# A change to a kernel

A Trainium2 kernel in raw Bass. Each change is traced through the code before it is run; then its result is given, and at the end why.

## The inputs

From the reference program:

~~~python
kernel_name = 'mk_vit_tower_d2_tok_img1024_r4_d17c4e'
~~~

The reference program's inputs, by name, type and shape:

~~~text
x: float32 [16, 3, 96, 96]
L0_tok_W: float32 [256, 768]
L0_tok_b: float32 [256]
L0_tok_cls_token: float32 [1, 1, 256]
L0_tok_pos_embed: float32 [1, 37, 256]
L0_attn_W_kv: float32 [256, 64]
L0_attn_g_kv: float32 [64]
L0_attn_W_kdec: float32 [64, 256]
L0_attn_W_vdec: float32 [64, 256]
L0_attn_W_q: float32 [256, 128]
L0_attn_W_qdec: float32 [128, 256]
L0_attn_W_krope: float32 [256, 512]
L0_attn_W_qrope: float32 [128, 512]
L0_attn_W_o: float32 [256, 256]
L0_ffn_shared_up: float32 [1, 256, 1024]
L0_ffn_shared_down: float32 [1, 1024, 256]
L0_ffn_routed_up: float32 [8, 256, 1024]
L0_ffn_routed_down: float32 [8, 1024, 256]
L0_ffn_router_w: float32 [256, 8]
L1_attn_w_in: float32 [256, 256]
L1_attn_w_x: float32 [256, 96]
L1_attn_w_dt: float32 [64, 256]
L1_attn_b_dt: float32 [256]
L1_attn_A_log: float32 [256, 16]
L1_attn_Dp: float32 [256]
L1_ffn_gate_weight: float32 [64, 256]
L1_ffn_e_bias: float32 [64]
L1_ffn_w1: float32 [64, 128, 256]
L1_ffn_w2: float32 [64, 256, 128]
L1_ffn_w3: float32 [64, 128, 256]
L1_ffn_shared_gate: float32 [256, 256]
L1_ffn_shared_up: float32 [256, 256]
L1_ffn_shared_down: float32 [256, 256]
~~~

## The kernel

This version passes the check below. Parts that the changes do not touch are left out, as marked.

~~~python
from contextlib import ExitStack
import numpy as np
import concourse.bass as bass
from concourse import mybir
F32 = mybir.dt.float32
BF16 = mybir.dt.bfloat16
ALU = mybir.AluOpType
ACT = mybir.ActivationFunctionType
AX = mybir.AxisListType
P = 128
B = 16
T = 37
NT = B * T
NTILE = -(-NT // P)
ROWS = [min(P, NT - P * t) for t in range(NTILE)]
NPAD = NTILE * P
HALF = NT // 2
D = 256
KP = 768 // P
LN_EPS = 1e-5
RMS_EPS = 1e-6
NH, HD, RD = 16, 16, 32
R_KV, R_Q = 64, 128
# ... lines 24 to 26 left out
GROUPS = [(g * GR, min(GR, NT - g * GR)) for g in range(-(-NT // GR))]
NG = len(GROUPS)
# ... lines 29 to 46 left out
NS = 16
R_DT = 64
# ... lines 49 to 68 left out
def vit_tower(nc, A, out):
    ctx = ExitStack()
    with ctx:
# ... lines 72 to 75 left out
        PS = ctx.enter_context(nc.psum_tensor("PS", [P, 8, 512], F32))
        h = sb("h", [P, NTILE, D])
        xn = sb("xn", [P, NTILE, D])
        xT = sb("xT", [P, 2, NPAD])
        stats = sb("stats", [P, NTILE, 6])
        mv = sb("mv", [P, NTILE, 2])
        std = sb("std", [P, NTILE])
        rstd = sb("rstd", [P, NTILE])
# ... lines 84 to 88 left out
        before = sb("before", [P, 8, 8])
# ... lines 90 to 97 left out
        w_x = sb("w_x", [P, 2, R_DT + 2 * NS])
        w_dt = sb("w_dt", [R_DT, D])
        b_dt = sb("b_dt", [P, 2])
        w_inT = sb("w_inT", [P, 2, D])
        sel_f = sb("sel_f", [NS, 2, P])
        BC = 48
        dtlow_w = sb("dtlow_w", [R_DT, D])
        dt_w = sb("dt_w", [P, 2, D])
        bc_w = sb("bc_w", [P, 2, BC])
# ... lines 107 to 148 left out
        ssq = sb("ssq", [P, NTILE])
        rms = sb("rms", [P, NTILE])
# ... lines 151 to 153 left out
        (hT0, xe, xeT, yT, ysb, yg, hTi) = views((P, (FT0, NT)), (HS, (SLOTS0, 2 * D)), (P, (SLOTS0, 2, TS)), (P, (2, TS)),
                                            (HS, (SLOTS0, 2 * D)), (P, (K0, NTILE, D)),
                                                 (P, (FT0, SLOTS0 * TS)))
# ... lines 157 to 176 left out
        gate_k = sb("gate_k", [P, K0, NTILE])
# ... lines 178 to 245 left out
        scan_in = sem("scan_in")
# ... lines 247 to 249 left out
        var_ready = sem("var_ready")
        std_ready = sem("std_ready")
        xn_ready = sem("xn_ready")
        xT_mm = sem("xT_mm")
        xT_lo = sem("xT_lo")
        xT_hi = sem("xT_hi")
# ... lines 256 to 269 left out
        dve_zeroed = sem("dve_zeroed")
# ... lines 271 to 274 left out
        yg_in = [[sem(f"yg_in{k}_{t}") for t in range(NTILE)] for k in range(K0)]
# ... lines 276 to 281 left out
        dtw_mm, dtw_ready = sem("dtw_mm"), sem("dtw_ready")
# ... lines 283 to 313 left out
            else:
                eng.wait_ge(hc_ready, sum(k not in BY_POOL for k in range(n + 1)))
        def out_bank(x, grp):
# ... lines 317 to 322 stand in the diff
        ROWS_IN = 16 * NTILE
        @block.sync
        def _(sp):
# ... lines 326 to 343 left out
            for dst, name in ((w_in[:, :, :], "w_in"), (w_x[:, :, :], "w_x"), (w_dt[:, :], "w_dt"),
                              (b_dt[:, :], "b_dt"), (a_log[:, :, :], "a_log"), (d_p[:, :], "d_p"),
                              (sel[:, :, :], "sel"), (w_inT[:, :, :], "w_inT"), (sel_f[:, :, :], "sel_f")):
                sp.dma_start(dst, A[name]).then_inc(scan_in, 16)
# ... lines 348 to 360 left out
            for t in range(NTILE):
                sp.wait_ge(xn_ready, NTILE + t + 1)
                sp.dma_start(xrow[t * P:t * P + ROWS[t], :], xn[0:ROWS[t], t, :]).then_inc(xg_in, 16)
# ... lines 364 to 389 left out
            for t in range(NTILE):
                sp.wait_ge(xn_ready, 3 * NTILE + t + 1)
                sp.dma_start(xg[t * P:t * P + ROWS[t], 0:D], xn[0:ROWS[t], t, :]).then_inc(xg_in, 16)
# ... lines 393 to 413 left out
            sp.dma_start(xg[4 * P:NT, D:XGW], gates1[0:ROWS[4], 4, :]).then_inc(xg_in, 16)
# ... lines 415 to 426 left out
            for t in range(NTILE):
                if t == 0:
                    sp.wait_ge(acc_added, 3)
# ... lines 430 to 436 stand in the diff
        @block.gpsimd
        def _(pool):
            nc.gpsimd.memset(vpad[:, :, :, :], 0.0).then_inc(pool_zeroed, 1)
            nc.gpsimd.memset(zeros[:, :], 0.0).then_inc(pool_zeroed, 1)
            for k in range(7):
# ... lines 442 to 444 left out
                nc.gpsimd.tensor_tensor(qk[:, u % 2, m, 0, :], r[:, 0, :], r[:, 1, :], ALU.subtract)
                nc.gpsimd.tensor_tensor(qk[:, u % 2, m, 1, :], r[:, 2, :], r[:, 3, :], ALU.add).then_inc(rope_done, 1)
            for u in range(2 * NG):
# ... lines 448 to 450 left out
                nc.gpsimd.tensor_tensor(prob[0:rows, u % PROBS, :, 0:rows], prob[0:rows, u % PROBS, :, 0:rows],
                                        rsum[0:rows, g % 2, 8 * x:8 * x + 8].unsqueeze(2).broadcast_to([rows, 8, rows]),
                                        ALU.mult).then_inc(p_ready, 1)
# ... lines 454 to 462 left out
            for t in range(NTILE):
                for k in range(K0):
                    nc.gpsimd.indirect_dma_start(
                        rows_by_expert, bass.IndirectOffsetOnAxis(ap=slots[0:ROWS[t], k, t:t + 1], axis=0),
                        xn[0:ROWS[t], t, :], None).then_inc(sorted_out, 16)
# ... lines 468 to 480 left out
            def fetch(k):
                for t in range(NTILE):
                    nc.gpsimd.indirect_dma_start(
                        yg[0:ROWS[t], k, t, :], None, rows_by_expert,
                        bass.IndirectOffsetOnAxis(ap=slots[0:ROWS[t], k, t:t + 1], axis=0)).then_inc(yg_in[k][t], 16)
# ... lines 486 to 500 left out
            nc.gpsimd.tensor_tensor(rest[32:32 + NS, :], cT, c3[0:NS, :], ALU.subtract).then_inc(c_rest, 1)
            pool.wait_ge(c_part, 2)
            nc.gpsimd.tensor_tensor(rest[64:64 + NS, :], rest[32:32 + NS, :], c3[32:32 + NS, :], ALU.subtract).then_inc(c_rest, 1)
            pool.wait_ge(inp_part, 1)
            pool.wait_ge(c_rest, 2)
            nc.gpsimd.tensor_tensor(rest[32:32 + NS, :], inpT, inp3[0:NS, :], ALU.subtract).then_inc(inp_rest, 1)
            pool.wait_ge(c_part, 3)
            pool.wait_ge(inp_part, 2)
            nc.gpsimd.tensor_tensor(rest[64:64 + NS, :], rest[32:32 + NS, :], inp3[32:32 + NS, :], ALU.subtract).then_inc(inp_rest, 1)
            pool.wait_ge(inp_rest, 2)
            for n in range(NS):
                pool.wait_ge(cb_ready, n + 1)
                if n in BY_POOL:
                    pool.wait_ge(scanned, 2 * n + 1)
                    pool.wait_ge(hc_used, n - 2)
                    nc.gpsimd.tensor_tensor(hc[:, n % 3, :], hs[:, n % 2, 0, :], cb_sb[:, n % 2, :],
                                            ALU.mult).then_inc(hcg_ready, 1)
# ... lines 518 to 523 left out
                nc.gpsimd.tensor_tensor(hc[:, 3 + n % 3, :], hs[:, n % 2, 1, :], cb_sb[:, n % 2, :],
                                        ALU.mult).then_inc(hcp_ready, 1)
# ... lines 526 to 555 left out
            for q in range(2):
# ... lines 557 to 559 left out
                pool.dma_start(acc_sb[0:ROWS[4], q, 4, :], acc[q][4 * P:NT, :]).then_inc(acc_in, 16)
# ... lines 561 to 563 left out
        def _(act):
            steps = [0]
            def link(ins):
                steps[0] += 1
# ... lines 568 to 577 stand in the diff
                nc.scalar.activation(kvsq[:, t, :], PS[:, KV_BANK[t], 0:R_KV], ACT.Square,
                                     accum_out=ssq[:, t:t + 1]).then_inc(sq_rms_ready, 1)
            act.wait_ge(sq_rms_ready, NTILE)
            nc.scalar.activation(rms[:, :], ssq[:, :], ACT.Sqrt, bias=RMS_EPS, scale=1.0 / R_KV).then_inc(sq_rms_ready, 1)
            act.wait_ge(rrms_qc_ready, 1)
            for t in range(NTILE):
                nc.scalar.activation(kvrow[:, t, :], PS[:, KV_BANK[t], 0:R_KV], ACT.Copy,
                                     scale=rrms[:, t:t + 1]).then_inc(kvrow_kvn_ready, 1)
            act.wait_ge(kvq_mm, NTILE + 2)
            nc.scalar.activation(kvn, PS[0:R_KV, 4:6, :].rearrange("p b n -> p (b n)")[:, 0:NT], ACT.Copy,
                                 scale=g_kv[:, 0:1]).then_inc(kvrow_kvn_ready, 1)
            act.wait_ge(pool_zeroed, 1)
            def v_of(i, g0, n, rows):
                src = PS[0:rows, 4 + i, (g0 % 2) * D:(g0 % 2 + n) * D].rearrange("p (g q r j d) -> p r (g q) j d", g=n, q=2, r=2, j=4)
                dst = vpad[0:rows, g0:g0 + n].rearrange("p g (q r j) c -> p r (g q) j c", q=2, r=2, j=4)
                for r in range(2):
                    last = nc.scalar.copy(dst[:, r, :, :, HD * r:HD * (r + 1)], src[:, r])
                return last
            def keep_v(i):
                act.wait_ge(v_mm, i + 1)
                if i < NG // 2 - 1:
# ... lines 599 to 603 left out
            def exps_of_heads(g):
# ... lines 605 to 608 left out
                for j in range(2):
                    act.wait_ge(max_ready, 2 * g + j + 1)
                    for i in range(4 * j, 4 * j + 4):
                        last = nc.scalar.activation(prob[0:rows, (2 * g) % PROBS, i, 0:rows],
                                                    PS[0:rows, j, (i % 4) * GR:(i % 4) * GR + rows], ACT.Exp,
                                                    bias=mx[0:rows, i:i + 1],
# ... lines 615 to 621 left out
            def keep_transposed(u):
# ... lines 623 to 626 left out
                for q in range(2):
                    k = 2 * u + q
                    act.wait_ge(pt_mm, k + 1)
                    nc.scalar.copy(probT[0:rows, u % 4, 4 * q:4 * q + 4, 0:rows],
                                   PS[0:rows, 4 + k % 2, 0:4 * GR].rearrange("p (c n) -> p c n", c=4)[:, :, 0:rows]).then_inc(pt_ready, 1)
            def keep_output(g):
                c0, rows = GROUPS[g]
                act.wait_ge(pv_mm, g + 1)
                nc.scalar.copy(OT[:, :, c0:c0 + rows],
                               PS[:, 7, 0:2 * GR].rearrange("p (m n) -> p m n", m=2)[:, :, 0:rows]).then_inc(o_ready, 1)
            for g in range(NG):
# ... lines 638 to 640 left out
                    keep_v(2)
                if g >= 2:
                    keep_output(g - 2)
# ... lines 644 to 649 stand in the diff
            keep_output(NG - 1)
            layernorm(1)
            act.wait_ge(route0_step, 1)
# ... lines 653 to 666 left out
                                             PS[:, z, 0:2 * width].rearrange("p (f n) -> p f n", f=2), ACT.Gelu).then_inc(gelu_done, 1)
            with act.Fori(0, big) as i:
                gelus(i, TS)
# ... lines 670 to 685 stand in the diff
            for c in range(2):
                act.wait_ge(dt_mm, c + 1)
                nc.scalar.activation(spa[:, c, :].rearrange("p (b n) -> p b n", b=2), PS[:, 4 + 2 * c:6 + 2 * c, 0:HALF], ACT.Abs,
                                     bias=b_dt[:, c:c + 1]).then_inc(sp_abs, 1)
            for c in range(2):
                act.wait_ge(sp_abs, c + 1)
                nc.scalar.activation(spa[:, c, :], spa[:, c, :], ACT.Exp, scale=-1.0).then_inc(spexp_ready, 1)
            act.wait_ge(spexp_ready, 2)
            for c in range(2):
                nc.scalar.activation(spa[:, c, :], spa[:, c, :], ACT.Ln, bias=1.0).then_inc(sp_ln, 1)
            act.wait_ge(bc_mm, 1)
            nc.scalar.copy(bT.rearrange("p (b n) -> p b n", b=2), PS[0:NS, 4:6, 0:HALF]).then_inc(b_ready, 1)
            nc.scalar.copy(cT.rearrange("p (b n) -> p b n", b=2), PS[32:32 + NS, 4:6, 0:HALF]).then_inc(c_ready, 1)
            act.wait_ge(c_ready, 1)
            nc.scalar.copy(c3[0:NS, :], cT).then_inc(c_part, 1)
            act.wait_ge(a_ready, 1)
            act.wait_ge(ring_ready, 1)
            for n in range(NS):
                for c in range(2):
# ... lines 705 to 709 left out
                    nc.scalar.activation(barA[:, k % BA, :].rearrange("p (b t) -> p b t", b=B)[:, :, 1:T],
                                         dt[:, c, :].rearrange("p (b t) -> p b t", b=B)[:, :, 1:T], ACT.Exp,
                                         scale=a_neg[:, c, n:n + 1]).then_inc(barA_ready, 1)
                if n == 0:
                    act.wait_ge(c_rest, 1)
                    nc.scalar.copy(c3[32:32 + NS, :], rest[32:32 + NS, :]).then_inc(c_part, 1)
                    act.wait_ge(inp_ready, 1)
                    nc.scalar.copy(inp3[0:NS, :], inpT).then_inc(inp_part, 1)
                    act.wait_ge(c_rest, 2)
                    nc.scalar.copy(c3[64:64 + NS, :], rest[64:64 + NS, :]).then_inc(c_part, 1)
                if n == 1:
                    act.wait_ge(inp_rest, 1)
                    nc.scalar.copy(inp3[32:32 + NS, :], rest[32:32 + NS, :]).then_inc(inp_part, 1)
# ... lines 723 to 726 left out
                nc.scalar.copy(cb_sb[:, n % 2, :], PS[:, 5:7, :].rearrange("p b n -> p (b n)")[:, 0:NT]).then_inc(cb_ready, 1)
                if n == 1:
                    act.wait_ge(inp_rest, 2)
                    nc.scalar.copy(inp3[64:64 + NS, :], rest[64:64 + NS, :]).then_inc(inp_part, 1)
            layernorm(3)
# ... lines 732 to 738 left out
            def keep_items(hh, q):
                act.wait_ge(t_mm, hh * 2 + (q + 1))
                nc.scalar.copy(xeT1[:, q, :], PS[:, 6 + q, 0:2 * MC]).then_inc(xeT1_ready, 1)
# ... lines 742 to 747 left out
            with act.Fori(0, mixed) as i:
                for s in range(2):
# ... lines 750 to 757 left out
                    for q in range(2):
                        act.wait_ge(sy_mm, hh * 2 + (GROUP + q + 1))
                        act.wait_ge(acc_done[q], hh * 16 + 16 * ZEROED)
                        nc.scalar.activation(ysp[:, q, :], PS[:, 6 + q, 0:D], ACT.Copy,
                                             scale=gate_cur[:, q:q + 1]).then_inc(ysp_ready, 1)
# ... lines 763 to 766 left out
        def _(dve):
            steps = [0]
            def step(ins):
                steps[0] += 1
                ins.then_inc(dve_step, 1)
            def settle():
                dve.wait_ge(dve_step, steps[0])
# ... lines 774 to 793 stand in the diff
                step(nc.vector.tensor_tensor(cmp_gt[:, :, :, :], sj, se, ALU.is_gt))
                link(nc.vector.tensor_tensor(cmp_eq[:, :, :, :], sj, se, ALU.is_equal))
                link(nc.vector.tensor_tensor(cmp_eq[:, :, :, :].rearrange("p t e j -> p t (e j)"),
                                             cmp_eq[:, :, :, :].rearrange("p t e j -> p t (e j)"),
                                             before[:, :, :].rearrange("p e j -> p (e j)").unsqueeze(1).broadcast_to([P, NTILE, 64]),
                                             ALU.mult))
                link(nc.vector.tensor_tensor(cmp_gt[:, :, :, :], cmp_gt[:, :, :, :], cmp_eq[:, :, :, :], ALU.add))
                link(nc.vector.tensor_reduce(rank[:, :, :], cmp_gt[:, :, :, :], AX.X, ALU.add))
            nc.vector.memset(zerosb[:, :], 0.0).then_inc(dve_zeroed, 1)
            nc.vector.memset(bc_w[:, :, :], 0.0).then_inc(dve_zeroed, 1)
            step(nc.vector.memset(inp3[:, :], 0.0))
            step(nc.vector.memset(c3[:, :], 0.0))
            link(nc.vector.memset(h[:, NTILE - 1, :], 0.0))
            dve.wait_ge(pos_in, 48)
# ... lines 808 to 818 stand in the diff
            settle()
            nc.vector.reciprocal(rrms[:, :], rms[:, :]).then_inc(rrms_qc_ready, 1)
            dve.wait_ge(kvq_mm, NTILE + 1)
# ... lines 822 to 824 left out
            def rope_product(k, j, bank, tab):
                return nc.vector.tensor_tensor(
                    rope_buffer(k)[:, j, :].rearrange("p (n b t) -> p n b t", n=2, t=T),
                    PS[:, bank:bank + 2, 0:HALF].rearrange("p n (b t) -> p n b t", t=T),
                    (ropet if k % 4 >= 2 else ropeq)[:, tab, :].unsqueeze(1).unsqueeze(1).broadcast_to([P, 2, 8, T]), ALU.mult)
# ... lines 830 to 848 left out
            nc.vector.tensor_tensor(qk[:, 1, 3, 0, :], r[:, 0, :], r[:, 1, :], ALU.subtract)
# ... lines 850 to 866 left out
            def invert_sums(u):
# ... lines 868 to 875 left out
                nc.vector.reciprocal(rs, rs).then_inc(sums_ready, 1)
            def add_attention(t):
                dve.wait_ge(wo_mm, t + 1)
                nc.vector.tensor_tensor(h[0:ROWS[t], t, :], PS[0:ROWS[t], WO_BANK[t], 0:D], h[0:ROWS[t], t, :],
# ... lines 880 to 894 stand in the diff
                return v[:, :].unsqueeze(2).broadcast_to([P, NTILE, n])
            link(nc.vector.tensor_reduce(r5[:, :], logits, AX.X, ALU.max))
            nc.vector.tensor_tensor(lg0[:, :, :], logits, over_e(r5), ALU.subtract).then_inc(route0_step, 1)
            dve.wait_ge(r0_exp, 1)
            link(nc.vector.tensor_reduce(r5[:, :], lg0[:, :, :], AX.X, ALU.add))
            link(nc.vector.reciprocal(r5[:, :], r5[:, :]))
            link(nc.vector.tensor_tensor(p0[:, :, :], lg0[:, :, :], over_e(r5), ALU.mult))
            dve.wait_ge(route_in, 10 * 16)
            rank_of(p0[:, :, :])
            nc.vector.scalar_tensor_tensor(chosen0b[:, :, :], rank[:, :, :], float(K0), over_e(validb), ALU.is_lt,
                                           ALU.mult).then_inc(route0_step, 1)
            for tiles in EARLY:
                a, b = tiles[0], tiles[-1] + 1
                nc.vector.tensor_tensor(h[:, a:b, :], h[:, a:b, :], xn[:, a:b, :], ALU.add).then_inc(y_taken, 1)
            step(nc.vector.tensor_tensor(h[:, LATE[0]:NTILE, :], h[:, LATE[0]:NTILE, :], xn[:, LATE[0]:NTILE, :], ALU.add))
# ... lines 910 to 918 left out
            link(nc.vector.tensor_tensor(nitems2[:, :, :], sized[:, :, :],
                                         nitems[:, :].unsqueeze(1).broadcast_to([P, 2, 8]), ALU.mult))
            flat_upto = upto_items[:, :, :].rearrange("p s e -> p (s e)")
            flat_items = nitems2[:, :, :].rearrange("p s e -> p (s e)")
            link(nc.vector.tensor_tensor_scan(flat_upto, ones16[:, :], flat_items, 0.0, ALU.mult, ALU.add))
            link(nc.vector.tensor_tensor(first_slot[:, :, :], upto_items[:, :, :], nitems2[:, :, :], ALU.subtract))
# ... lines 925 to 927 left out
            link(nc.vector.tensor_scalar(first_row[:, :, :], first_slot[:, :, :], float(TS), 1.0, ALU.mult, ALU.add))
            step(nc.vector.tensor_reduce(counts[:, 0:2], place2[:, :, :], AX.X, ALU.add))
            link(nc.vector.tensor_tensor(first_row[:, :, :], first_row[:, :, :], sized[:, :, :], ALU.mult))
# ... lines 931 to 933 left out
            link(nc.vector.tensor_tensor(slot_of[:, :, :], slot_of[:, :, :], chosen0b[:, :, :], ALU.mult))
            for t in range(NTILE):
                step(nc.vector.max(slots8[:, t, :], slot_of[:, t, :]))
            settle()
# ... lines 938 to 940 left out
            for s in range(SLOTS0):
                step(nc.vector.scalar_tensor_tensor(in_reach[:, s, :, :], two, float(TS * (s + 1)), two, ALU.is_le, ALU.mult))
# ... lines 943 to 979 left out
            link(nc.vector.scalar_tensor_tensor(last_first[:, :], flat_items[0:1, :], 0.0,
                                                     first_slot[0:1, :, :].rearrange("p s e -> p (s e)"), ALU.is_gt, ALU.mult))
# ... lines 982 to 986 left out
            for k in range(K0):
                link(nc.vector.tensor_tensor(rank[:, :, :], slot_of[:, :, :],
                                             slots8[:, :, k:k + 1].broadcast_to([P, NTILE, 8]), ALU.is_equal))
                link(nc.vector.tensor_tensor(rank[:, :, :], rank[:, :, :], p0[:, :, :], ALU.mult))
                link(nc.vector.tensor_reduce(gate_k[:, k, :], rank[:, :, :], AX.X, ALU.add))
# ... lines 992 to 999 left out
            for grp, tiles in enumerate(EARLY):
                dve.wait_ge(y_mm, grp + 1)
                for t in tiles:
                    last = nc.vector.tensor_tensor(h[0:ROWS[t], t, :], PS[0:ROWS[t], 4 + grp, (t % 2) * D:(t % 2 + 1) * D],
                                                   h[0:ROWS[t], t, :], ALU.add)
                last.then_inc(y_taken, 1)
            def keep_sums(i, width):
                for s in range(SLOTS0):
# ... lines 1008 to 1014 left out
                    for j, n in enumerate(PART[width]):
# ... lines 1016 to 1021 left out
            dve.wait_ge(y_taken, 2 * NE)
            def add_late(t):
# ... lines 1024 to 1041 stand in the diff
            for c in range(2):
                dve.wait_ge(sp_abs, c + 1)
                nc.vector.tensor_scalar(spb[:, c, :].rearrange("p (b n) -> p b n", b=2), PS[:, 4 + 2 * c:6 + 2 * c, 0:HALF],
                                        b_dt[:, c:c + 1], 0.0, ALU.add, ALU.max).then_inc(sp_taken, 1)
            dve.wait_ge(sp_taken, 2)
            nc.vector.tensor_scalar(spb, spb, DT_MAX - DT_MIN, DT_MIN, ALU.mult, ALU.add).then_inc(sp_max, 1)
# ... lines 1048 to 1051 left out
            for c in range(2):
                dve.wait_ge(sp_ln, c + 1)
                nc.vector.scalar_tensor_tensor(dt[:, c, :], spa[:, c, :], DT_MAX - DT_MIN, spb[:, c, :], ALU.mult,
# ... lines 1055 to 1057 left out
                nc.vector.tensor_tensor(dtu[:, c, :], dt[:, c, :], u[:, c, :], ALU.mult).then_inc(dtu_ready, 1)
            for c in range(2):
                last = nc.vector.tensor_scalar(du[:, c, :], u[:, c, :], d_p[:, c:c + 1], None, ALU.mult)
# ... lines 1061 to 1063 left out
            nc.vector.tensor_tensor(inpT.rearrange("p (b n) -> p b n", b=2), PS[0:NS, 6:8, 0:HALF],
                                    bT.rearrange("p (b n) -> p b n", b=2), ALU.mult).then_inc(inp_ready, 1)
            IB = PS[:, 3:5, :].rearrange("p b n -> p (b n)")[:, 0:NT]
            for n in range(NS):
                dve.wait_ge(ib_mm, n + 1)
                for c in range(2):
# ... lines 1070 to 1075 left out
                    nc.vector.tensor_tensor_scan(hs[:, n % 2, c, :], barA[:, k % BA, :], IB, 0.0, ALU.mult, ALU.add).then_inc(scanned, 1)
                if n not in BY_POOL:
                    dve.wait_ge(cb_ready, n + 1)
                    dve.wait_ge(scanned, 2 * n + 1)
# ... lines 1080 to 1091 stand in the diff
                    nc.vector.tensor_tensor(hT1[:, slot, n * HALF:(n + 1) * HALF], silu_g[:, n, :], PS[:, 2 * n + 1, 0:HALF],
                                            ALU.mult).then_inc(hT_ready, 1)
            def add_output(x, gate, grps=(0, 1, 2)):
                for grp in grps:
# ... lines 1096 to 1098 left out
                    for t in tiles:
                        y = PS[0:ROWS[t], out_bank(x, grp), (t % 2) * D:(t % 2 + 1) * D]
                        if gate is None:
                            last = nc.vector.tensor_tensor(h[0:ROWS[t], t, :], y, h[0:ROWS[t], t, :], ALU.add)
                        else:
                            last = nc.vector.scalar_tensor_tensor(h[0:ROWS[t], t, :], y, gate(t), h[0:ROWS[t], t, :],
                                                                  ALU.mult, ALU.add)
# ... lines 1106 to 1115 left out
            settle()
# ... lines 1117 to 1120 left out
            link(nc.vector.tensor_tensor(tmp[:, :, :].rearrange("p t (g e) -> p (t g) e", g=NGRP),
                                         sfc[:, :, :].rearrange("p t (g e) -> p (t g) e", g=NGRP),
                                         gscore[:, :, :].rearrange("p t g -> p (t g)").unsqueeze(2).broadcast_to([P, NTILE * NGRP, 8]),
                                         ALU.mult))
            for t in range(NTILE):
                step(nc.vector.max(top8[:, t, :], tmp[:, t, :]))
            settle()
            for t in range(NTILE):
                step(nc.vector.match_replace(tmp[:, t, :], top8[:, t, :], tmp[:, t, :], REMOVED))
            settle()
            link(nc.vector.tensor_scalar(chosen[:, :, :], tmp[:, :, :], REMOVED, None, ALU.is_equal))
            nc.vector.tensor_copy(chosenb[:, :, :], chosen[:, :, :]).then_inc(choice_ready, 1)
            step(nc.vector.tensor_tensor(scores[:, :, :], scores[:, :, :], chosen[:, :, :], ALU.mult))
# ... lines 1134 to 1137 left out
            link(nc.vector.tensor_tensor(active[:, 1:2], active[:, 1:2], active[:, 0:1], ALU.subtract))
# ... lines 1139 to 1142 left out
            nc.vector.tensor_scalar(onehot[:, ND1:NLIST], place[:, :], upto_n[:, 1:2], active[:, 1:2], ALU.is_equal,
                                    ALU.mult).then_inc(route1_step, 1)
# ... lines 1145 to 1168 left out
            nc.vector.scalar_tensor_tensor(gates1[:, :, 1:NR1 + 1], earlier, float(CAP), scores[:, :, :],
                                           ALU.is_lt, ALU.mult).then_inc(choice_ready, 1)
# ... lines 1171 to 1209 left out
            with dve.Fori(0, mixed) as i:
                for s in range(2):
# ... lines 1212 to 1223 left out
                    for q in range(2):
# ... lines 1225 to 1227 left out
                        nc.vector.tensor_tensor(hTs[:, q, :], sgs[:, q, :], PS[:, 6 + q, 3 * MC:4 * MC], ALU.mult).then_inc(hTs_ready, 1)
# ... lines 1229 to 1239 left out
            for q in range(2):
                dve.wait_ge(acc_in, 64)
                nc.vector.tensor_tensor(h[:, 0:4, :], h[:, 0:4, :], acc_sb[:, q, 0:4, :], ALU.add).then_inc(acc_added, 1)
                nc.vector.tensor_tensor(h[0:ROWS[4], 4, :], h[0:ROWS[4], 4, :], acc_sb[0:ROWS[4], q, 4, :], ALU.add).then_inc(acc_added, 1)
# ... lines 1244 to 1246 left out
        def _(pe):
            mm = nc.tensor.matmul
            def keep_busy(bank, n):
                for _ in range(n):
                    mm(PS[:, bank, :], zerosb[:, 0:P], zerosb[:, :], start=True, stop=True)
            def transpose_xn(l, fill=0):
                for t in range(NTILE):
                    pe.wait_ge(xn_ready, NTILE * l + t + 1)
# ... lines 1255 to 1264 stand in the diff
            keep_busy(7, 7)
            def embed(k, t):
                return mm(PS[0:ROWS[t], t, 0:D], patches[:, k, t * P:t * P + ROWS[t]], wtok[:, k, :], start=k == 0, stop=k == KP - 1)
# ... lines 1268 to 1275 left out
                embed(KP - 1, t).then_inc(embed_mm, 1)
            pe.wait_ge(pos_in, 48)
            keep_busy(7, 16)
# ... lines 1279 to 1284 stand in the diff
            for n in range(2):
                for c in range(2):
                    last = mm(PS[:, 2 + n, 0:HALF], wq[:, c, :], xT[:, c, half(n)], start=c == 0, stop=c == 1)
            last.then_inc(kvq_mm, 1)
            for t in range(NTILE):
                pe.wait_ge(kvrow_kvn_ready, t + 1)
                last = nc.tensor.transpose(PS[0:R_KV, 4 + t // 4, (t % 4) * P:(t % 4 + 1) * P], kvrow[:, t, :], ident[:, :])
# ... lines 1292 to 1294 left out
            for u in range(4):
                p = u // 2
                for part in range(3):
# ... lines 1298 to 1303 left out
                    for n in range(2):
                        if u % 2 == 0:
                            last = mm(PS[:, bank + n, 0:HALF], wqa[:, m, :] if part else wqb[:, p, :], qc[:, half(n)], start=True, stop=True)
                        else:
                            for c in range(2):
                                last = mm(PS[:, bank + n, 0:HALF], wkar[:, c, m, :] if part else wkbr[:, c, p, :], xT[:, c, half(n)],
# ... lines 1310 to 1376 left out
            def project_out(t):
# ... lines 1378 to 1380 left out
                        pe.wait_ge(h_attn, t)
                else:
                    pe.wait_ge(exp_ready, 3 * NG - 1)
# ... lines 1384 to 1393 stand in the diff
                    project_out(2)
                if g == 0:
                    pe.wait_ge(v_ready, 3)
                transpose_p(2 * g)
# ... lines 1398 to 1405 stand in the diff
            times_v(NG - 1)
            project_out(4)
            keep_busy(7, 10)
# ... lines 1409 to 1414 stand in the diff
            def rows_of_slots(s):
                pe.wait_ge(route0_step, 3 + s)
                for j in range(2):
# ... lines 1418 to 1423 left out
            for f in range(FT0):
# ... lines 1425 to 1427 left out
                for n in range(2):
                    for c in range(2):
                        last = mm(PS[:, 2 * z + n, 0:HALF], w0up[:, SHARED, c, f * P:(f + 1) * P], xT[:, c, half(n)],
# ... lines 1431 to 1444 left out
            for grp, tiles in enumerate(EARLY):
                pe.wait_ge(y_taken, grp + 1)
                for t in tiles:
                    for f in range(FT0):
                        if t == 0:
                            pe.wait_ge(gelu_done, f + 1)
                        last = mm(PS[0:ROWS[t], 4 + grp, (t % 2) * D:(t % 2 + 1) * D],
                                  hT0[:, f, t * P:t * P + ROWS[t]], w0dn[:, SHARED, f, :], start=f == 0, stop=f == FT0 - 1)
                last.then_inc(y_mm, 1)
            def transpose_item(s, width):
                for j, n in enumerate(PART[width]):
# ... lines 1456 to 1464 left out
            def item_pair(i, width):
                for s in range(SLOTS0):
# ... lines 1467 to 1485 left out
                    for c in range(2):
                        pe.wait_ge(yT_ready, i * (SLOTS0 * 2) + (2 * s + c + 1))
                        for j, n in enumerate(PART[width]):
# ... lines 1489 to 1496 left out
            for t in LATE:
                for f in range(FT0):
# ... lines 1499 to 1517 stand in the diff
            pe.wait_ge(dtw_ready, 3)
# ... lines 1519 to 1524 stand in the diff
                last.then_inc(dt_mm, 1)
            for c in range(2):
                for n in range(2):
                    for k in range(2):
                        last = mm(PS[:, 2 * c + n, 0:HALF], w_in[:, k, c * P:(c + 1) * P], xT[:, k, half(n)], start=k == 0, stop=k == 1)
                last.then_inc(u_mm, 1)
            pe.wait_ge(sp_taken, 1)
            for n in range(2):
                for k in range(2):
                    last = mm(PS[0:BC, 4 + n, 0:HALF], bc_w[:, k, :], xT[:, k, half(n)], start=k == 0, stop=k == 1)
# ... lines 1535 to 1537 left out
            for k in range(2):
                pe.wait_ge(dtu_ready, k + 1)
                for n in range(2):
                    last = mm(PS[0:NS, 6 + n, 0:HALF], a_neg[:, k, :], dtu[:, k, half(n)], start=k == 0, stop=k == 1)
# ... lines 1542 to 1545 left out
            def add_to_y(src, c):
                for t in range(NTILE):
                    last = mm(PS[0:ROWS[t], t // 2, (t % 2) * D + c * P:(t % 2) * D + (c + 1) * P],
                              src[:, t * P:t * P + ROWS[t]], ident[:, :], start=False, stop=False, skip_group_check=True)
# ... lines 1550 to 1559 left out
            for n in range(NS):
# ... lines 1561 to 1581 left out
            add_products(NS - 2)
            add_products(NS - 1)
            for bank in range(3):
                last = mm(PS[:, bank, :], zerosb[:, 0:P], zerosb[:, :], start=False, stop=True, skip_group_check=True)
            last.then_inc(yscan_mm, 1)
# ... lines 1587 to 1592 stand in the diff
            def expert_up(s, halves=(0, 1)):
                for n in halves:
                    for j in range(2):
                        for c in range(2):
                            w = (2 * j + c) * F1
                            last = mm(PS[:, 2 * n + j, 0:HALF], w1s[:, s, w:w + F1], xT[:, c, half(n)], start=c == 0, stop=c == 1)
                    last.then_inc(gu_mm, 1)
            def expert_down(s, x, grps=(0, 1, 2)):
                for grp in grps:
# ... lines 1602 to 1604 left out
                    for t in tiles:
                        last = mm(PS[0:ROWS[t], out_bank(x, grp), (t % 2) * D:(t % 2 + 1) * D],
                                  hT1[:, s, t * P:t * P + ROWS[t]], w1s[:, s, 4 * F1:4 * F1 + D], start=True, stop=True)
# ... lines 1608 to 1726 left out
    before = np.broadcast_to(np.tril(np.ones((8, 8), f), -1), (P, 8, 8))
# ... lines 1728 to 1759 left out
    I = {k: np.asarray(v) for k, v in inputs.items()}
# ... lines 1761 to 1813 left out
~~~

## The check

Each version is built for the chip and then run in the instruction-level simulator with its race detector on. The run must end, and the outputs must be finite and agree with the reference within bounds. A version can fail by a data race, a semaphore race, a deadlock, NaN or inf, wrong values, a read of memory that it has not written, or a refusal by the build. The simulator fills memory that was never written with NaN and refuses most reads of bytes that still belong to an earlier tile. The race detector takes semaphore waits and drains, with what follows from them, as order. Queue order serves between TensorE's matmuls and transposes, except in the row-tile case below; on another engine it does not order a compute instruction's write after an earlier compute instruction's read, whatever the distance. It also counts as data races, when nothing orders them, two engines on one PSUM bank and 32-partition quadrant, reads included; two matmuls from different row tiles of one tiling mode into one bank and quadrant; and two Pool instructions in which different Q7 cores both read or both write the same 16 partitions, the cores being counted from each operand's start partition. A wait on an engine's compute instruction covers its earlier compute instructions. Most reads of SBUF or PSUM bytes last written under another tensor's name are refused, padding included.

## Change 1, to the kernel above

~~~diff
--- before.py
+++ after.py
@@ -317,6 +317,7 @@
             return 6 if grp == 2 and isinstance(x, int) and x < 2 else (4, 5, 4)[grp]
         def first_half(i, s):
             return i * 2 + s
+        LN_PARTS = ((0, 4), (4, NTILE))
         EARLY = [(0, 1)]
         LATE = [2, 3, 4]
         NE = len(EARLY)
@@ -430,7 +431,7 @@
                 sp.wait_ge(y1_taken, total * (3 * SLOTS1) + (12 + t // 2 + 1))
                 sp.dma_start(out[t * P:t * P + ROWS[t], :], h[0:ROWS[t], t, :]).then_inc(out_done, 16)
             sp.wait_ge(out_done, 16 * NTILE)
-        KV_BANK = (0, 1, 6, 7, 5)
+        KV_BANK = (0, 6, 7, 5, 1)
         WO_BANK = (6, 6, 6, 0, 1)
         def rope_buffer(k):
             return rt_c if k % 3 == 2 else rt[:, k % 3]
@@ -568,10 +569,12 @@
                 ins.then_inc(act_step, 1)
                 act.wait_ge(act_step, steps[0])
             def layernorm(l):
-                act.wait_ge(var_ready, l + 1)
-                nc.scalar.activation(std[:, :], mv[:, :, 1], ACT.Sqrt, bias=LN_EPS).then_inc(std_ready, 1)
-                act.wait_ge(xT_mm, l + 1)
-                nc.scalar.copy(xT[:, 1, :], PS[:, 2:4, :].rearrange("p b n -> p (b n)")[:, 0:NPAD]).then_inc(xT_hi, 1)
+                for p, (a, b) in enumerate(LN_PARTS):
+                    act.wait_ge(var_ready, 2 * l + p + 1)
+                    nc.scalar.activation(std[:, a:b], mv[:, a:b, 1], ACT.Sqrt, bias=LN_EPS).then_inc(std_ready, 1)
+                for p, (a, b) in enumerate(LN_PARTS):
+                    act.wait_ge(xT_mm, 2 * l + p + 1)
+                    nc.scalar.copy(xT[:, 1, a * P:b * P], PS[:, 2 + p, 0:(b - a) * P]).then_inc(xT_hi, 1)
             layernorm(0)
             for t in range(NTILE):
                 act.wait_ge(kvq_mm, t + 1)
@@ -644,6 +647,8 @@
                 if g:
                     keep_transposed(2 * g - 1)
                 exps(2 * g + 1)
+                if g == NG - 1:
+                    nc.scalar.activation(rms[:, :], ssq[:, :], ACT.Sqrt, bias=RMS_EPS, scale=1.0 / R_KV)
                 keep_transposed(2 * g)
             keep_output(NG - 2)
             keep_transposed(2 * NG - 1)
@@ -670,16 +675,6 @@
             with act.Fori(big, iters0) as i:
                 gelus(i, TSS)
             nc.scalar.activation(rms[:, :], ssq[:, :], ACT.Sqrt, bias=RMS_EPS, scale=1.0 / R_KV)
-            act.wait_ge(dtw_mm, 1)
-            nc.scalar.copy(dtlow_w[:, :], PS[0:R_DT, 4, 0:D]).then_inc(dtw_ready, 1)
-            act.wait_ge(dtw_mm, 2)
-            act.wait_ge(dve_zeroed, 2)
-            for w in range(2):
-                last = nc.scalar.copy(bc_w[:, :, 32 * w:32 * w + NS],
-                                      PS[:, 5, 0:4 * NS].rearrange("p (k w n) -> p k w n", k=2, w=2)[:, :, w, :])
-            last.then_inc(dtw_ready, 1)
-            act.wait_ge(dtw_mm, 3)
-            nc.scalar.copy(dt_w[:, :, :].rearrange("p k n -> p (k n)"), PS[:, 3, :]).then_inc(dtw_ready, 1)
             layernorm(2)
             act.wait_ge(scan_in, 9 * 16)
             nc.scalar.activation(a_neg[:, :, :], a_log[:, :, :], ACT.Exp).then_inc(a_exp, 1)
@@ -774,20 +769,23 @@
             def link(ins):
                 step(ins)
                 settle()
-            def layernorm(l, with_stats=False):
-                for t in range(0 if with_stats else NTILE):
-                    step(nc.vector.bn_stats(stats[:, t, :], h[:, t, :]))
+            def layernorm(l, last_tile):
                 settle()
-                for t in range(NTILE):
+                for t in range(*LN_PARTS[0]):
                     last = nc.vector.bn_aggr(mv[:, t, :], stats[:, t, :])
                 last.then_inc(var_ready, 1)
-                dve.wait_ge(std_ready, l + 1)
-                link(nc.vector.reciprocal(rstd[:, :], std[:, :]))
-                for t in range(NTILE):
-                    nc.vector.tensor_scalar(xn[:, t, :], h[:, t, :], mv[:, t, 0:1], rstd[:, t:t + 1],
-                                            ALU.subtract, ALU.mult).then_inc(xn_ready, 1)
-                dve.wait_ge(xT_mm, l + 1)
-                nc.vector.tensor_copy(xT[:, 0, :], PS[:, 0:2, :].rearrange("p b n -> p (b n)")[:, 0:NPAD]).then_inc(xT_lo, 1)
+                last_tile()
+                settle()
+                nc.vector.bn_aggr(mv[:, NTILE - 1, :], stats[:, NTILE - 1, :]).then_inc(var_ready, 1)
+                for p, (a, b) in enumerate(LN_PARTS):
+                    dve.wait_ge(std_ready, 2 * l + p + 1)
+                    link(nc.vector.reciprocal(rstd[:, a:b], std[:, a:b]))
+                    for t in range(a, b):
+                        nc.vector.tensor_scalar(xn[:, t, :], h[:, t, :], mv[:, t, 0:1], rstd[:, t:t + 1],
+                                                ALU.subtract, ALU.mult).then_inc(xn_ready, 1)
+                for p, (a, b) in enumerate(LN_PARTS):
+                    dve.wait_ge(xT_mm, 2 * l + p + 1)
+                    nc.vector.tensor_copy(xT[:, 0, a * P:b * P], PS[:, p, 0:(b - a) * P]).then_inc(xT_lo, 1)
             def rank_of(score):
                 sj = score.unsqueeze(2).broadcast_to([P, NTILE, 8, 8])
                 se = score.unsqueeze(3).broadcast_to([P, NTILE, 8, 8])
@@ -808,11 +806,13 @@
             for t in range(NTILE):
                 step(nc.vector.tensor_tensor(h[0:ROWS[t], t, :], pos_rows[0:ROWS[t], t, :], cls_rows[0:ROWS[t], t, :], ALU.add))
             settle()
-            for t in range(NTILE):
+            def add_embedding(t):
                 dve.wait_ge(embed_mm, t + 1)
                 link(nc.vector.tensor_tensor(h[0:ROWS[t], t, :], PS[0:ROWS[t], t, 0:D], h[0:ROWS[t], t, :], ALU.add))
                 step(nc.vector.bn_stats(stats[:, t, :], h[:, t, :]))
-            layernorm(0, with_stats=True)
+            for t in range(NTILE - 1):
+                add_embedding(t)
+            layernorm(0, lambda: add_embedding(NTILE - 1))
             step(nc.vector.memset(mx[:, :], 0.0))
             step(nc.vector.memset(rsum[:, :, :], 0.0))
             dve.wait_ge(sq_rms_ready, NTILE + 1)
@@ -880,15 +880,30 @@
                                         ALU.add).then_inc(h_attn, 1)
                 dve.wait_ge(h_attn, t + 1)
                 step(nc.vector.bn_stats(stats[:, t, :], h[:, t, :]))
+            def keep_scan_weights(g):
+                if g == 0:
+                    dve.wait_ge(dtw_mm, 1)
+                    nc.vector.tensor_copy(dtlow_w[:, :], PS[0:R_DT, 7, 0:D]).then_inc(dtw_ready, 1)
+                if g == 1:
+                    dve.wait_ge(dtw_mm, 2)
+                    dve.wait_ge(dve_zeroed, 2)
+                    for w in range(2):
+                        last = nc.vector.tensor_copy(bc_w[:, :, 32 * w:32 * w + NS],
+                                                     PS[:, 6, 0:4 * NS].rearrange("p (k w n) -> p k w n", k=2, w=2)[:, :, w, :])
+                    last.then_inc(dtw_ready, 1)
+                if g == 2:
+                    dve.wait_ge(dtw_mm, 3)
+                    nc.vector.tensor_copy(dt_w[:, :, :].rearrange("p k n -> p (k n)"), PS[:, 6, :]).then_inc(dtw_ready, 1)
             for g in range(NG):
                 shift_scores(g)
+                keep_scan_weights(g)
                 invert_sums(2 * g)
                 if g >= 4:
                     add_attention(g - 4)
                 invert_sums(2 * g + 1)
-            for t in range(NG - 4, NTILE):
+            for t in range(NG - 4, NTILE - 1):
                 add_attention(t)
-            layernorm(1, with_stats=True)
+            layernorm(1, lambda: add_attention(NTILE - 1))
             dve.wait_ge(route0_mm, 1)
             logits = PS[:, 7, 0:NTILE * 8].rearrange("p (t e) -> p t e", t=NTILE)
             def over_e(v, n=8):
@@ -1024,18 +1039,21 @@
                 dve.wait_ge(late_mm, t - LATE[0] + 1)
                 step(nc.vector.tensor_tensor(h[0:ROWS[t], t, :], PS[0:ROWS[t], t - LATE[0], 0:D], h[0:ROWS[t], t, :], ALU.add))
                 settle()
-            for k in (1, 0):
-                for t in range(NTILE):
-                    if k == 0 and t < len(LATE):
-                        add_late(LATE[t])
-                    dve.wait_ge(yg_in[k][t], 16)
-                    step(nc.vector.scalar_tensor_tensor(h[0:ROWS[t], t, :], yg[0:ROWS[t], k, t, :],
-                                                        gate_k[0:ROWS[t], k, t:t + 1], h[0:ROWS[t], t, :],
-                                                        ALU.mult, ALU.add))
-                    settle()
-                    if k == 0:
-                        step(nc.vector.bn_stats(stats[:, t, :], h[:, t, :]))
-            layernorm(2, with_stats=True)
+            def add_routed(k, t):
+                dve.wait_ge(yg_in[k][t], 16)
+                link(nc.vector.scalar_tensor_tensor(h[0:ROWS[t], t, :], yg[0:ROWS[t], k, t, :],
+                                                    gate_k[0:ROWS[t], k, t:t + 1], h[0:ROWS[t], t, :],
+                                                    ALU.mult, ALU.add))
+            def close_tile(t):
+                if t in LATE:
+                    add_late(t)
+                add_routed(0, t)
+                step(nc.vector.bn_stats(stats[:, t, :], h[:, t, :]))
+            for t in range(NTILE):
+                add_routed(1, t)
+            for t in range(NTILE - 1):
+                close_tile(t)
+            layernorm(2, lambda: close_tile(NTILE - 1))
             dve.wait_ge(a_exp, 1)
             nc.vector.tensor_scalar(a_neg[:, :, :], a_neg[:, :, :], -1.0, None, ALU.mult).then_inc(a_ready, 1)
             nc.vector.memset(barA.rearrange("p r (b t) -> p r b t", b=B)[:, :, :, 0:1], 0.0).then_inc(ring_ready, 1)
@@ -1080,12 +1098,14 @@
                     if n >= 3:
                         dve.wait_ge(hc_used, n - 2)
                     nc.vector.tensor_tensor(hc[:, n % 3, :], hs[:, n % 2, 0, :], cb_sb[:, n % 2, :], ALU.mult).then_inc(hc_ready, 1)
+            def add_scan(t):
+                link(nc.vector.tensor_tensor(h[0:ROWS[t], t, :], PS[0:ROWS[t], t // 2, (t % 2) * D:(t % 2 + 1) * D],
+                                             h[0:ROWS[t], t, :], ALU.add))
+                step(nc.vector.bn_stats(stats[:, t, :], h[:, t, :]))
             dve.wait_ge(yscan_mm, 1)
-            for t in range(NTILE):
-                step(nc.vector.tensor_tensor(h[0:ROWS[t], t, :], PS[0:ROWS[t], t // 2, (t % 2) * D:(t % 2 + 1) * D],
-                                             h[0:ROWS[t], t, :], ALU.add))
-            settle()
-            layernorm(3)
+            for t in range(NTILE - 1):
+                add_scan(t)
+            layernorm(3, lambda: add_scan(NTILE - 1))
             def hidden(x, slot, halves=(0, 1)):
                 for n in halves:
                     dve.wait_ge(silu_ready, x * 2 + (n + 1))
@@ -1255,10 +1275,12 @@
                     for c in range(2):
                         last = nc.tensor.transpose(PS[:, 2 * c + t // 4, (t % 4) * P:(t % 4 + 1) * P],
                                                    xn[:, t, c * P:(c + 1) * P], ident[:, :])
-                last.then_inc(xT_mm, 1)
+                    if t in (NTILE - 2, NTILE - 1):
+                        last.then_inc(xT_mm, 1)
                 keep_busy(7, fill)
-                pe.wait_ge(xT_lo, l + 1)
-                pe.wait_ge(xT_hi, l + 1)
+            def need_xT(l, p):
+                pe.wait_ge(xT_lo, 2 * l + p + 1)
+                pe.wait_ge(xT_hi, 2 * l + p + 1)
             def half(n):
                 return slice(n * HALF, (n + 1) * HALF)
             pe.wait_ge(dve_zeroed, 1)
@@ -1279,6 +1301,8 @@
             transpose_xn(0, 4)
             pe.wait_ge(attn_in, 9 * 16)
             for t in range(NTILE):
+                if t in (0, NTILE - 1):
+                    need_xT(0, t // (NTILE - 1))
                 for c in range(2):
                     last = mm(PS[:, KV_BANK[t], 0:R_KV], xT[:, c, t * P:(t + 1) * P], wkv[:, c, :], start=c == 0, stop=c == 1)
                 last.then_inc(kvq_mm, 1)
@@ -1384,10 +1408,30 @@
                 for m in range(2):
                     last = mm(PS[0:ROWS[t], WO_BANK[t], 0:D], OT[:, m, t * P:t * P + ROWS[t]], wo[:, m, :], start=m == 0, stop=m == 1)
                 last.then_inc(wo_mm, 1)
+            def scan_low_weights():
+                for e in range(2):
+                    last = mm(PS[0:R_DT, 7, 0:D], w_x[:, e, 0:R_DT], w_inT[:, e, :], start=e == 0, stop=e == 1)
+                last.then_inc(dtw_mm, 1)
+            def scan_bc_weights():
+                for k in range(2):
+                    for e in range(2):
+                        last = mm(PS[:, 6, k * 2 * NS:(k + 1) * 2 * NS], w_inT[:, e, k * P:(k + 1) * P], w_x[:, e, R_DT:R_DT + 2 * NS],
+                                  start=e == 0, stop=e == 1)
+                last.then_inc(dtw_mm, 1)
+            def scan_dt_weights():
+                pe.wait_ge(dtw_ready, 2)
+                for k in range(2):
+                    last = mm(PS[:, 6, k * D:(k + 1) * D], dtlow_w[:, k * P:(k + 1) * P], w_dt[:, :], start=True, stop=True)
+                last.then_inc(dtw_mm, 1)
             keep_busy(7, 4)
+            pe.wait_ge(scan_in, 9 * 16)
+            scan_low_weights()
             for g in range(NG):
-                if g < 4:
-                    keep_busy(6 if g else 7, (4, 6, 5, 4)[g])
+                if g == 1:
+                    pe.wait_ge(dtw_ready, 1)
+                    keep_busy(7, 6)
+                if g == 2:
+                    scan_dt_weights()
                 if g + 1 < NG:
                     next_scores(g + 1)
                 else:
@@ -1398,8 +1442,11 @@
                 if g:
                     times_v(g - 1)
                 else:
-                    keep_busy(6, 7)
+                    keep_busy(6, 2)
+                    scan_bc_weights()
                 transpose_p(2 * g + 1)
+                if g == 2:
+                    pe.wait_ge(dtw_ready, 3)
                 if g in (3, 4):
                     project_out(g - 3)
             project_out(3)
@@ -1409,6 +1456,8 @@
             transpose_xn(1, 5)
             pe.wait_ge(route_in, 10 * 16)
             for t in range(NTILE):
+                if t in (0, NTILE - 1):
+                    need_xT(1, t // (NTILE - 1))
                 for c in range(2):
                     last = mm(PS[:, 7, 8 * t:8 * t + 8], xT[:, c, t * P:(t + 1) * P], rw0[:, c, :], start=c == 0, stop=c == 1)
             last.then_inc(route0_mm, 1)
@@ -1499,19 +1548,6 @@
                     last = mm(PS[0:ROWS[t], t - LATE[0], 0:D], hT0[:, f, t * P:t * P + ROWS[t]], w0dn[:, SHARED, f, :],
                               start=f == 0, stop=f == FT0 - 1)
                 last.then_inc(late_mm, 1)
-            pe.wait_ge(scan_in, 9 * 16)
-            for e in range(2):
-                last = mm(PS[0:R_DT, 4, 0:D], w_x[:, e, 0:R_DT], w_inT[:, e, :], start=e == 0, stop=e == 1)
-            last.then_inc(dtw_mm, 1)
-            for k in range(2):
-                for e in range(2):
-                    last = mm(PS[:, 5, k * 2 * NS:(k + 1) * 2 * NS], w_inT[:, e, k * P:(k + 1) * P], w_x[:, e, R_DT:R_DT + 2 * NS],
-                              start=e == 0, stop=e == 1)
-            last.then_inc(dtw_mm, 1)
-            pe.wait_ge(dtw_ready, 1)
-            for k in range(2):
-                last = mm(PS[:, 3, k * D:(k + 1) * D], dtlow_w[:, k * P:(k + 1) * P], w_dt[:, :], start=True, stop=True)
-            last.then_inc(dtw_mm, 1)
             for t in range(1, NTILE):
                 pe.wait_ge(yg_in[0][t], 16)
                 keep_busy(7, 4)
@@ -1519,6 +1555,8 @@
             transpose_xn(2, 4)
             for c in range(2):
                 for n in range(2):
+                    if c == 0:
+                        need_xT(2, n)
                     for k in range(2):
                         last = mm(PS[:, 4 + 2 * c + n, 0:HALF], dt_w[:, k, c * P:(c + 1) * P], xT[:, k, half(n)],
                                   start=k == 0, stop=k == 1)
@@ -1587,6 +1625,8 @@
             keep_busy(7, 24)
             transpose_xn(3, 4)
             for t in range(NTILE):
+                if t in (0, NTILE - 1):
+                    need_xT(3, t // (NTILE - 1))
                 for c in range(2):
                     last = mm(PS[:, 7, NR1 * t:NR1 * (t + 1)], xT[:, c, t * P:(t + 1) * P], gw1[:, c, :], start=c == 0, stop=c == 1)
             last.then_inc(route1_mm, 1)
~~~

### Trace

1. The hunks, in order.
 - `LN_PARTS = ((0, 4), (4, NTILE))` is new; NTILE is 5.
 - `KV_BANK` is permuted to (0, 6, 7, 5, 1).
 - Scalar `layernorm`: two Sqrts on `std`, two copies into `xT[:, 1]` from banks 2 and 3; var_ready, std_ready, xT_mm and xT_hi now count two per call.
 - Scalar: an extra Sqrt of `ssq` into `rms` at g == NG-1. The three scan-weight copies are removed.
 - Vector `layernorm`: aggregation and xn in two parts, `last_tile()` between; `xT[:, 0]` from banks 0 and 1.
 - Vector: `add_embedding`, `keep_scan_weights`, `add_routed`/`close_tile` and `add_scan`.
 - Tensor: xT_mm at t = 3 and 4; `need_xT`; scan-weight products moved into attention, on banks 7 and 6; filler matmuls changed; the old block removed.

2. Layernorm counts. For call l, Vector adds var_ready after tiles 0..3 and again after tile 4, so the values are 2l+1 and 2l+2. Scalar waits `2 * l + p + 1` and adds std_ready to the same values. Vector waits those before each `reciprocal`. For l = 0 these are 1, 2; for l = 2, 5, 6; for l = 3, 7, 8. Transposes add xT_mm at t = 3 and t = 4, giving the same pairs. Each semaphore has one incrementing engine. Calls 0 to 3 appear on Scalar, Vector and Tensor alike, and every printed Vector call passes a callable. The counts agree.

3. Is `mv` or `stats` read too early? The first `settle()` covers bn_stats of tiles 0..3, each issued through `step`. `last_tile()` ends in a `step`, and the next `settle()` covers tile 4. `mv[:, t, 0:1]` is read after std_ready, which follows Scalar's wait on var_ready, which follows bn_aggr; the increment on tile 3 covers tiles 0..2. `rstd` is made by `link`. Rewrites in the next call come after the std_ready wait (stats, mv) and the xT_mm wait (rstd, xn read by the transposes). Tile 4's padding rows have the memset of h. No race.

4. PSUM in the split transposes. Tiles 0..3 go to banks 0 and 2, tile 4 to banks 1 and 3, at column 0. Part 0 reads 512 columns of `PS[:, p]` and `PS[:, 2 + p]`; part 1 reads 128. While Tensor writes banks 1 and 3 for tile 4, Scalar may read bank 2 and Vector bank 0; the banks differ. Could a transpose overwrite sums not yet added? Embedding sums in banks 0..4, late sums in 0..2 and scan sums in 0..2 are all read by Vector before the first xn, because `last_tile()` runs before the first `reciprocal`. The wait on `xn_ready` orders them. Bank 3 no longer holds the dt product; its GELU reads feed expert rows that reach yg, so they precede xn too.

5. First consumers of xT. For l = 0, KV tile 0 writes bank 0 after `need_xT(0, 0)`, so Vector has emptied bank 0. Tiles 1..3 use banks 6, 7, 5 and read columns below 512. Tile 4 calls `need_xT(0, 1)`, then writes bank 1, which Vector has emptied. The q products write banks 2 and 3 afterwards, with Scalar's copies done. Does tile 3 in bank 5 meet the kvrow transposes? Transpose t = 4 writes bank 5 only after kvrow_kvn_ready 5, past Scalar's reads of KV_BANK[3]. Routing calls at l = 1 and 3 follow the same two waits. For l = 2, `half(0)` is columns 0:296, inside part 0; `half(1)` is 296:592 and `need_xT(2, 1)` precedes it. The u products in banks 0..3 come after both. Every new early start has its wait.

6. How many groups? `keep_v` runs to `NG // 2 - 1`, `keep_v(2)` is last and v_ready 3 is awaited, so NG is 6. The attention loop has g = 0..5.

7. The low product. Tensor waits `scan_in, 9 * 16`, then writes `PS[0:R_DT, 7, 0:D]` behind `keep_busy(7, 4)`, which already owned bank 7. The nine loads stand ahead of the xn_ready waits printed on the sync queue; the lines before them are left out. Vector at g = 0 waits dtw_mm 1 and copies bank 7. Who writes bank 7 next? The g == 0 filler there is gone; `pe.wait_ge(dtw_ready, 1)` stands at the head of g = 1, ahead of `keep_busy(7, 6)` and `times_v(0)`. Scalar's bank 7 reads are `keep_output`, from g = 2. Closed by that wait.

8. The bc product. At g = 0 Tensor waits v_ready 3, so bank 6 is past Scalar's `keep_v(2)`, then runs `keep_busy(6, 2)` and `scan_bc_weights()`. Columns 0:64 are two sequential start/stop groups, so no group is open across another's start. Vector at g = 1 waits dtw_mm 2 and dve_zeroed 2, then copies n-blocks to columns 0:16 and 32:48 of the 48-wide `bc_w`. At g = 2 `scan_dt_weights` waits dtw_ready 2 before rewriting bank 6 in full. Vector copies it at g = 2 after dtw_mm 3. `pe.wait_ge(dtw_ready, 3)` then stands before `project_out(0)`, the first WO write of bank 6, at g = 3. The later dt wait on 3 still holds. PSUM reads on Vector in fp32 are legal, and K = 64 products start at partition 0.

9. Can these waits cycle? Vector g = 1 needs dtw_mm 2, issued after `transpose_p(0)`; that needs the products of `invert_sums(0)`, done at Vector g = 0. Vector g = 2 needs dtw_mm 3, issued after Tensor's g = 1 with `transpose_p(3)`; that needs `invert_sums(3)`, done at Vector g = 1. Scalar's g = 2 exps need `shift_scores(2)`, which precedes `keep_scan_weights(2)`. Tensor's wait for 3 at the end of g = 2 needs only Vector's copy, with dtw_mm 3 already issued. No cycle shows in the printed lines.

10. The extra `rms` Sqrt has no semaphore. Its earlier reader, `reciprocal(rrms, rms)`, is behind `rrms_qc_ready`, which Scalar awaited. The later Sqrt into `rms` is the next write: `keep_transposed` increments pt_ready after the extra one, Tensor consumes it, and Scalar waits pv_mm, so that write is ordered. `ssq` is unchanged since.

11. Routed sums. `add_routed(1, t)` is linked for all tiles; `close_tile(t)` adds the late sum for t = 2, 3, 4 with late_mm 1, 2, 3, then k = 0, then bn_stats. Each tile gets the same terms; only the order of addition moves. Tile 4's late sum is now added inside `last_tile()`, still before xn. `add_scan` links before its bn_stats.

12. Weighing. The riskiest new access is the dt product in bank 6 amid attention, closed by `pe.wait_ge(dtw_ready, 2)` before and `pe.wait_ge(dtw_ready, 3)` after. What remains is unseen: waits on the sync queue before the scan loads. Nothing printed fails; the forecast is a pass.

Verdict before the run: it passes the check (chance of passing: 88 in 100).

### Result

The version passed the check. It also gave the right result on a Trainium2 chip.

## Why change 1 passed

A near version failed with a data race:

~~~text
PsumBankConflict: PSUM bank conflict (core 0): DVE READ(PS) and the earlier PE WRITE(PS) both use PSUM bank 6, partitions 0-31, and nothing orders them: the earlier instruction is PE instruction #228 and engine DVE is only synchronized with PE instructions through #226.
Prior Instruction I-3740 :  PE Matmult out=[dt.float32@PS_set+3072:[[4096, 128], [1, 512]]] in=[dt.bfloat16@zerosb_set:[[512, 128], [1, 512]], dt.bfloat16@zerosb_set:[[512, 128], [1, 128]]] start_tensor_calc=True stop_tensor_calc=True tile_size=(128, 128) tile_position=(0, 0) 
[cut]
~~~

From that version to this one:

~~~diff
--- before.py
+++ after.py
@@ -1443,6 +1443,6 @@
                     times_v(g - 1)
                 else:
+                    keep_busy(6, 2)
                     scan_bc_weights()
-                    keep_busy(6, 2)
                 transpose_p(2 * g + 1)
                 if g == 2:
~~~

One place where a small reordering breaks this change is the shared use of PSUM bank 6 at g == 0. `scan_bc_weights()` puts its product there, raises `dtw_mm` to 2, and Vector reads it at g == 1 after `dve.wait_ge(dtw_mm, 2)`. That wait covers TensorE only through the last product matmul, so nothing may write bank 6 between it and Vector's copies.

Here `keep_busy(6, 2)` stands before `scan_bc_weights()`, so TensorE queue order and the increment cover both fillers. At g == 1 the printed filler is `keep_busy(7, 6)`. The next printed write of bank 6, `scan_dt_weights()`, first waits `dtw_ready` 2, which Vector raises after its copies.

The near version issued the fillers after the product. Its message names a `zerosb` matmul, PE #228, on bank 6, with DVE synchronized only through #226. The two unordered instructions are likely the two fillers, and the reader is likely the first `bc_w` copy; the message does not print the read's address. The fillers also overwrite the whole bank with zero products, so the values would be at risk too (not run). The bank rule comes from the check's text, and the PSUM page likewise says that two engines on one bank and quadrant collide.

The trace in hindsight. Step 8 decided it: it records that Tensor "runs `keep_busy(6, 2)` and `scan_bc_weights()`", with the copies behind `dtw_mm` 2, but never says why that order matters.

Step 3 is false where the rewrite of `mv` comes "after the std_ready wait (stats, mv)": `tensor_scalar` reads `mv` after that wait, so the `xT_mm` wait orders it.

Step 11 is false in "only the order of addition moves": each tile keeps its order, k = 1, then the late sum for tiles 2 to 4, then k = 0; only the interleaving of tiles moves.

Steps 6, 8 and 9 lean on left-out lines for NG, `v_ready` and the score waits. The pass settles for the simulator the doubts over cycles and the sync queue's loads; the chip run gave right results.

To carry over. When products move into a loop with filler matmuls, check that every filler on a product's PSUM bank is issued before the product's first matmul, with the increment that the reader awaits on its last, or after a wait on that reader.
